# A change to a kernel

A Trainium2 kernel in raw Bass. Each change is traced through the code before it is run; then its result is given, and at the end why.

## The inputs

From the reference program:

~~~python
kernel_name = 'mk_macaron_d1_jaxref_r8_dc1da6'
~~~

The reference program's inputs, by name, type and shape:

~~~text
L0_attn_x: float32 [16, 256, 128]
L0_attn_Wq: float32 [128, 1024]
L0_attn_Wk: float32 [128, 1024]
L0_attn_Wv: float32 [128, 1024]
L0_attn_Wo: float32 [1024, 128]
L0_ffn_Wr: float32 [128, 8]
L0_ffn_br: float32 [8]
L0_ffn_W1: float32 [8, 128, 512]
L0_ffn_b1: float32 [8, 512]
L0_ffn_W2: float32 [8, 512, 128]
L0_ffn_b2: float32 [8, 128]
~~~

## The kernel

This version passes the check below. Parts that the changes do not touch are left out, as marked.

~~~python
from contextlib import ExitStack
import concourse.bass as bass
from concourse import mybir
F32 = mybir.dt.float32
F32R = mybir.dt.float32r
I32 = mybir.dt.int32
U32 = mybir.dt.uint32
ALU = mybir.AluOpType
ACT = mybir.ActivationFunctionType
AX = mybir.AxisListType
P = 128
BATCH, SEQ, D = 16, 256, 128
HEADS, HEAD = 16, 64
EXPERTS, DFF = 8, 512
TILES = BATCH * SEQ // P
QT = SEQ // P
PARTS = 2
PT = TILES // PARTS
NGP = PT + EXPERTS
NG = PARTS * NGP
FC = DFF // P
HALF = HEADS // 2
PAIRS = HALF // 2
EPS = 1e-5
ROW = 4
RING = 4
C_ID, C_LOW, C_ONE = 0, P, 2 * P
C_ROPE = 3 * P
C_DESC = C_ROPE + 4 * QT * HEAD
C_THR = C_DESC + EXPERTS
C_TIX = C_THR + PT
C_ALL = C_TIX + NGP
def constants():
    import numpy as np
    f = np.float32
    c = np.zeros((P, C_ALL), f)
    c[:, C_ID:C_ID + P] = np.eye(P, dtype=f)
    c[:, C_LOW:C_LOW + P] = np.triu(np.ones((P, P), f), 1)
    c[:, C_ONE:C_ONE + P] = 1
    pos = np.arange(SEQ, dtype=f)
    i = np.arange(HEAD // 2, dtype=f)
    cos, sin = [], []
    for s in (1.0, 4.0, 16.0):
        freq = f(1.0) / np.power(f(10000.0 * s), f(2.0) * i / f(HEAD), dtype=f)
        ang = pos[:, None] * freq[None, :]
        cos.append(np.cos(ang))
        sin.append(np.sin(ang))
    cos = np.mean(np.stack(cos), 0, dtype=f)
    sin = np.mean(np.stack(sin), 0, dtype=f)
    scale = f(HEAD) ** f(-0.5)
    for n, (a, b) in enumerate(((cos, cos), (sin, -sin))):
        t = np.concatenate([a, b], 1).reshape(QT, P, HEAD).transpose(1, 0, 2).reshape(P, QT * HEAD)
        at = C_ROPE + n * QT * HEAD
        c[:, at:at + QT * HEAD] = t * scale
        c[:, at + 2 * QT * HEAD:at + 3 * QT * HEAD] = t
    c[:, C_DESC:C_DESC + EXPERTS] = np.arange(EXPERTS, 0, -1)
    c[:, C_THR:C_THR + PT] = P * np.arange(PT)
    c[:, C_TIX:C_TIX + NGP] = np.arange(NGP)
    return c
def macaron_kernel(nc, x, wq, wk, wv, wo, wr, br, w1, b1, w2, b2, consts, out):
    x_t = x.rearrange("b (n p) d -> p (b n) d", p=P)
    out_t = out.rearrange("b (n p) d -> p (b n) d", p=P)
    grouped_x = [nc.dram_tensor(f"grouped_x{k}", [NGP * P, D], F32).ap() for k in range(PARTS)]
    grouped_y = [nc.dram_tensor(f"grouped_y{k}", [NGP * P, D], F32).ap() for k in range(PARTS)]
    with ExitStack() as ctx:
        def sb(name, shape, dt=F32):
            return ctx.enter_context(nc.sbuf_tensor(name, shape, dt))
        def sem(name):
            return ctx.enter_context(nc.semaphore(name))
        bank = [ctx.enter_context(nc.psum_tensor(f"bank{n}", [P, 512], F32)) for n in range(8)]
        con = sb("con", [P, C_ALL])
        X = sb("X", [P, TILES, D])
        XN = sb("XN", [P, TILES, D])
        W1_hi = sb("W1_hi", [P, EXPERTS * DFF], F32R)
        W2 = sb("W2", [P, EXPERTS * FC * D])
        b1_rows = sb("b1_rows", [EXPERTS * FC, P])
        b1_col = sb("b1_col", [P, EXPERTS * FC])
        b2_all = sb("b2_all", [P, EXPERTS * D])
        Wr = sb("Wr", [P, EXPERTS])
        br_all = sb("br_all", [P, EXPERTS])
        zero = sb("zero", [P, D])
        ones = sb("ones", [P, PT * EXPERTS])
        w_raw = sb("w_raw", [P, 6, 512])
        w_hi = sb("w_hi", [P, 6, 512], F32R)
# ... lines 85 to 87 left out
        mv = sb("mv", [P, TILES, 2])
        ln = sb("ln", [P, 6, TILES])
        rstd = ln[:, 5, :]
        XNT = sb("XNT", [P, 2, ROW * P])
        R = sb("R", [P, 8, TILES * EXPERTS])
        small = sb("small", [P, 12, TILES])
        first_le = sb("first_le", [P, PARTS, NGP, EXPERTS - 1])
        expert_f = sb("expert_f", [P, NG])
        expert_of = sb("expert_of", [P, NG], I32)
        place = sb("place", [P, TILES], U32)
        half_gate = sb("half_gate", [P, TILES])
        XG = sb("XG", [P, RING, D])
        XT_hi = sb("XT_hi", [P, 2, P], F32R)
        XT_lo = sb("XT_lo", [P, 2, P], F32R)
        shared = sb("shared", [P, 4 * DFF])
        Hs = shared[:, 0:2 * DFF].rearrange("p (r f) -> p r f", r=2)
        HT = shared[:, 2 * DFF:4 * DFF].rearrange("p (r c t) -> p r c t", r=2, c=FC)
        Y = sb("Y", [P, RING, D])
        xn = sb("xn", [P, QT, D])
        xT_hi = sb("xT_hi", [P, SEQ], F32R)
        xT_lo = sb("xT_lo", [P, SEQ], F32R)
        rot_u = sb("rot_u", [P, 2, 512])
        rot_w = sb("rot_w", [P, 2, 512])
        rot = XN[:, 0:2 * QT * 4, :].rearrange("p (k t c) d -> p k t (c d)", k=2, t=QT)
        qk_hi = sb("qk_hi", [P, 2, PAIRS, 2, SEQ], F32R)
        qk_lo = sb("qk_lo", [P, 2, PAIRS, 2, SEQ], F32R)
        W1_lo = qk_hi[:, :, :, :, :].rearrange("p h j k s -> p (h j k s)")
        V = sb("V", [P, 2, QT, 512])
# ... lines 116 to 118 left out
        E = sb("E", [P, 4, QT, SEQ])
        W1_raw = (E[:, :, :, :].rearrange("p r t s -> p (r t s)"), V[:, :, :, :].rearrange("p h t s -> p (h t s)"))
        W1_HALF = EXPERTS * DFF // 2
        ET = sb("ET", [P, 2, QT * SEQ])
        OT = shared[:, :].rearrange("p (j s) -> p j s", j=HEADS // 2)
        ident = con[:, C_ID:C_ID + P]
        lower = con[:, C_LOW:C_LOW + P]
        ones_sq = con[:, C_ONE:C_ONE + P]
        def table(kind, which, tt):
            at = C_ROPE + ((2 * kind + which) * QT + tt) * HEAD
            return con[:, at:at + HEAD]
        x_in = [sem(f"x_in{n}") for n in range(4)]
        con_in = sem("con_in")
# ... lines 132 to 134 left out
        const_set = sem("const_set")
        zero_fill = sem("zero_fill")
# ... lines 137 to 140 left out
        w_lo_set = sem("w_lo_set")
# ... lines 142 to 146 left out
        def link(eng, ins):
            ins.then_inc(dve_step, 1)
            steps[0] += 1
            eng.wait_ge(dve_step, steps[0])
        class Sems:
            pass
        def ffn_sems(n):
            s = Sems()
            s.var_ready = sem(f"f{n}_var_ready")
            s.sqrt_ready = sem(f"f{n}_sqrt_ready")
            s.normed = sem(f"f{n}_normed")
            s.turned = sem(f"f{n}_turned")
            s.turned_out = sem(f"f{n}_turned_out")
            s.logits = sem(f"f{n}_logits")
            s.shifted = sem(f"f{n}_shifted")
            s.exped = sem(f"f{n}_exped")
            s.onehot = sem(f"f{n}_onehot")
            s.ranked = sem(f"f{n}_ranked")
            s.placed = sem(f"f{n}_placed")
            s.routed = sem(f"f{n}_routed")
            s.scattered = [sem(f"f{n}_scattered{k}") for k in range(PARTS)]
            s.xg_in = [sem(f"f{n}_xg_in{r}") for r in range(RING)]
            s.xt_mm = sem(f"f{n}_xt_mm")
            s.xt_hi_out = sem(f"f{n}_xt_hi_out")
            s.xt_lo_out = sem(f"f{n}_xt_lo_out")
            s.h_mm = sem(f"f{n}_h_mm")
            s.h_out = sem(f"f{n}_h_out")
            s.ht_mm = sem(f"f{n}_ht_mm")
            s.ht_out = sem(f"f{n}_ht_out")
            s.y_mm = sem(f"f{n}_y_mm")
            s.y_out = sem(f"f{n}_y_out")
            s.y_stored = [sem(f"f{n}_y_stored{r}") for r in range(RING)]
            s.gathered = [sem(f"f{n}_gathered{r}") for r in range(TILES // ROW)]
            s.added = sem(f"f{n}_added")
            s.measured = sem(f"f{n}_measured")
            return s
        ffn = [ffn_sems(0), ffn_sems(1)]
        ln2_var = sem("ln2_var")
# ... lines 185 to 193 left out
        turn_mm = sem("turn_mm")
# ... lines 195 to 208 left out
        attn_done = wo_added
        block = ctx.enter_context(nc.Block())
        LOGIT_BANK, X_BANK = 6, (0, 7)
        def ffn_load_store(sp, s):
            def load(part, j, r, free):
                if free is not None:
                    sp.wait_ge(s.xt_mm, free)
                sp.dma_start(XG[:, r, :], grouped_x[part][bass.ds((j - part * NGP) * P, P), :]).then_inc(s.xg_in[r], 16)
            def store(part, j, r):
                sp.wait_ge(s.y_out, j + 1)
                sp.dma_start(grouped_y[part][bass.ds((j - part * NGP) * P, P), :], Y[:, r, :]).then_inc(s.y_stored[r], 16)
            behind = 2 * RING
            for part in range(PARTS):
                sp.wait_ge(s.scattered[part], 16 * PT)
                first = part * NGP // RING
                if part == 0:
                    for j in range(behind):
                        load(0, j, j % RING, j - RING + 1 if j >= RING else None)
                else:
                    with sp.Fori(first, first + behind // RING) as q:
                        for r in range(RING):
                            load(part, q * RING + r, r, q * RING + (r - RING + 1))
                            store(part - 1, q * RING + (r - behind), r)
                with sp.Fori(first + behind // RING, first + NGP // RING) as q:
                    for r in range(RING):
                        load(part, q * RING + r, r, q * RING + (r - RING + 1))
                        store(part, q * RING + (r - behind), r)
            for j in range(NG - behind, NG):
                store(PARTS - 1, j, j % RING)
        def ffn_tensor(pe, s, n):
# ... lines 239 to 251 left out
            def turn_x(j, r, q):
                pe.wait_ge(s.xg_in[r], (q + 1) * 16)
                if not (isinstance(j, int) and j < 2):
                    pe.wait_ge(s.xt_lo_out, j - 1)
                pe.transpose(bank[X_BANK[r % 2]][:, 0:P], XG[:, r, :], ident).then_inc(s.xt_mm, 1)
            experts = [pe.alloc_register(f"f{n}_expert{r}") for r in range(RING)]
            def load_expert(q, r):
                pe.reg_load(experts[r % RING], expert_of[0:1, bass.ds(q * RING + r, 1)])
            def expert(r):
                return pe.snap(experts[r % RING], min_val=0, max_val=EXPERTS - 1)
            def slot(q, r, w1=True, th=True, tx=True, w2=True, ahead=True):
                j, p = q * RING + r, r % 2
                if w1:
# ... lines 265 to 310 left out
        def turn_rows(pe, s, g):
            pe.wait_ge(s.normed, ROW * (g + 1))
            if g >= 2:
                pe.wait_ge(s.turned_out, g - 1)
            for k in range(ROW):
                mm = pe.transpose(bank[g % 2][:, k * P:(k + 1) * P], XN[:, g * ROW + k, :], ident)
            mm.then_inc(s.turned, 1)
        def rank(pe, s, part):
            pe.wait_ge(s.onehot, part + 1)
            cols = slice(part * PT * EXPERTS, (part + 1) * PT * EXPERTS)
            pe.matmul(bank[3][:, cols], lower, R[:, 3, cols], start=True, stop=True)
            pe.matmul(bank[4][:, cols], ones_sq, R[:, 3, cols], start=True, stop=True).then_inc(s.ranked, 1)
        def logits(pe, s, g):
            pe.wait_ge(s.turned_out, g + 1)
# ... lines 325 to 329 left out
        def of_part(part):
            return slice(part * PT, (part + 1) * PT)
        def act_sqrt(act, sl, var_ready, count, sqrt_ready):
            act.wait_ge(var_ready, count)
            act.activation(ln[:, 1, sl], ln[:, 0, sl], ACT.Sqrt).then_inc(sqrt_ready, 1)
        def turned_out(act, s, g):
            act.wait_ge(s.turned, g + 1)
            if g >= 2:
                act.wait_ge(s.logits, g - 1)
            act.activation(XNT[:, g % 2, :], bank[g % 2][:, :], ACT.Copy).then_inc(s.turned_out, 1)
        def ffn_scalar(act, s, n):
            def exps(part):
                cols = slice(part * PT * EXPERTS, (part + 1) * PT * EXPERTS)
                act.wait_ge(s.shifted, part + 1)
                act.activation(R[:, 4, cols], R[:, 1, cols], ACT.Exp).then_inc(s.exped, 1)
            if n == 0:
                act_sqrt(act, of_part(0), s.var_ready, 1, s.sqrt_ready)
                for g in range(PT // ROW):
                    turned_out(act, s, g)
                act_sqrt(act, of_part(1), s.var_ready, 2, s.sqrt_ready)
                act.wait_ge(w1_in, 16 * 2)
                for k in range(2):
                    act.activation(W1_hi[:, k * W1_HALF:(k + 1) * W1_HALF], W1_raw[k], ACT.Copy
                                   ).then_inc(w1_hi_set, 1)
                exps(0)
            else:
                exps(0)
                act_sqrt(act, of_part(1), s.var_ready, 2, s.sqrt_ready)
            for g in range(PT // ROW, TILES // ROW):
                turned_out(act, s, g)
            exps(1)
            def copy_x(j, p):
                act.wait_ge(s.xt_mm, j + 1)
                if not (isinstance(j, int) and j < 2):
                    act.wait_ge(s.h_mm, j - 1)
                act.activation(XT_hi[:, p, :], bank[X_BANK[p]][:, 0:P], ACT.Copy).then_inc(s.xt_hi_out, 1)
            def slot(j, p, xt=True):
                act.wait_ge(s.h_mm, j + 1)
                if not (isinstance(j, int) and j < 2):
                    act.wait_ge(s.ht_mm, j - 1)
                act.activation(Hs[:, p, :], bank[1 + p][:, :], ACT.Copy).then_inc(s.h_out, 1)
                if xt:
                    copy_x(j + 2, p)
            copy_x(0, 0)
            copy_x(1, 1)
            slot(0, 0)
            slot(1, 1)
            with act.Fori(1, NG // 2 - 2) as q:
                for p in range(2):
                    slot(q * 2 + p, p)
            slot(NG - 4, 0)
            if n == 0:
                act_sqrt(act, slice(0, PT - RING), ln2_var, 1, ln2_sqrt)
            slot(NG - 3, 1)
            slot(NG - 2, 0, xt=False)
            slot(NG - 1, 1, xt=False)
        def norm_stats(dve, sl, s_var, s_sqrt, count):
            link(dve, dve.tensor_scalar(ln[:, 0, sl], mv[:, sl, 1], EPS, None, ALU.add))
            dve.drain().then_inc(s_var, 1)
            dve.wait_ge(s_sqrt, count)
            link(dve, dve.reciprocal(ln[:, 2, sl], ln[:, 1, sl]))
            link(dve, dve.tensor_tensor(ln[:, 3, sl], ln[:, 0, sl], ln[:, 2, sl], ALU.mult))
            link(dve, dve.tensor_tensor(ln[:, 4, sl], ln[:, 1, sl], ln[:, 3, sl], ALU.add))
            link(dve, dve.tensor_scalar(ln[:, 3, sl], ln[:, 4, sl], 0.5, None, ALU.mult))
            link(dve, dve.reciprocal(rstd[:, sl], ln[:, 3, sl]))
# ... lines 395 to 400 left out
        def aggregate(dve, tiles):
            for t in tiles:
                ins = dve.bn_aggr(mv[:, t, :], stats[:, t, :])
            link(dve, ins)
        def normalise(dve, s, tiles):
            for t in tiles:
                dve.tensor_scalar(XN[:, t, :], X[:, t, :], mv[:, t, 0:1], rstd[:, t:t + 1],
                                  ALU.subtract, ALU.mult).then_inc(s.normed, 1)
        def split_w1(dve, n):
            dve.wait_ge(w1_in, 16 * 2 * (n + 1))
            dve.wait_ge(w1_hi_set, 2)
            for k in range(2):
                cols = slice(k * W1_HALF, (k + 1) * W1_HALF)
                dve.tensor_tensor(W1_lo[:, cols], W1_raw[k], W1_hi[:, cols].bitcast(F32), ALU.subtract
                                  ).then_inc(w1_lo_set, 1)
        def ffn_vector(dve, s, n):
            if n == 0:
                for part in range(PARTS):
                    row_stats(dve, part)
                    aggregate(dve, range(part * PT, (part + 1) * PT))
                    norm_stats(dve, of_part(part), s.var_ready, s.sqrt_ready, part + 1)
                    normalise(dve, s, range(part * PT, (part + 1) * PT))
                route(dve, s, n, 0)
                split_w1(dve, n)
                route(dve, s, n, 1)
            else:
                dve.wait_ge(wo_added, BATCH)
                for t in range(TILES - QT, TILES):
                    ins = dve.bn_stats(stats[:, t, :], X[:, t, :])
                link(dve, ins)
                aggregate(dve, range(TILES - QT, TILES))
                norm_stats(dve, of_part(1), s.var_ready, s.sqrt_ready, 2)
                normalise(dve, s, range(PT, TILES))
                split_w1(dve, n)
                route(dve, s, n, 1)
            multiply(dve, s, n)
        def route(dve, s, n, part):
# ... lines 438 to 443 left out
            def te(ap):
                return ap.rearrange("p (t e) -> p t e", e=EXPERTS)
            def et(ap):
                return ap.rearrange("p (e t) -> p e t", t=PT)
            def by_tile(v):
                return v.unsqueeze(2).to_broadcast([P, PT, EXPERTS])
# ... lines 450 to 465 left out
            dve.tensor_tensor(te(oh), te(cand), by_tile(cm), ALU.is_equal).then_inc(s.onehot, 1)
            dve.wait_ge(s.ranked, part + 1)
            link(dve, dve.tensor_copy(et(cnt), te(bank[4][:, cols]).rearrange("p t e -> p e t")))
            dve.wait_ge(const_set, 2)
            link(dve, dve.tensor_tensor_scan(inc, ones[:, :], cnt, 0.0, ALU.mult, ALU.add))
            link(dve, dve.tensor_tensor(exc, inc, cnt, ALU.subtract))
            link(dve, dve.tensor_reduce(n_of, et(cnt), AX.X, ALU.add))
# ... lines 473 to 494 left out
            link(dve, dve.tensor_scalar(half_gate[:, sl], gate, 0.5, None, ALU.mult))
        def add_back(dve, s, t):
            row = slice(t, t + 1) if isinstance(t, int) else bass.ds(t, 1)
            dve.scalar_tensor_tensor(out=X[:, row, :].squeeze(1), in0=XN[:, row, :].squeeze(1),
                                     scalar=half_gate[:, row], in1=X[:, row, :].squeeze(1),
                                     op0=ALU.mult, op1=ALU.add).then_inc(s.added, 1)
        def multiply(dve, s, n):
            dve.wait_ge(s.routed, PARTS)
            experts = [dve.alloc_register(f"dve_f{n}_expert{r}") for r in range(RING)]
            def load_expert(q, r):
                dve.reg_load(experts[r % RING], expert_of[0:1, bass.ds(q * RING + r, 1)])
            def expert(r):
                return dve.snap(experts[r % RING], min_val=0, max_val=EXPERTS - 1)
            def relu(q, r, ahead=True):
                j, p = q * RING + r, r % 2
                e = expert(r)
                dve.wait_ge(s.ht_mm, j + 1)
                if not (isinstance(j, int) and j < 2):
                    dve.wait_ge(s.y_mm, j - 1)
                for c in range(FC):
                    ins = dve.tensor_scalar(HT[:, p, c, :], bank[3 + p][:, c * P:(c + 1) * P],
                                            b1_col[:, bass.ds(e * FC + c, 1)], 0.0, ALU.add, ALU.max)
                ins.then_inc(s.ht_out, 1)
                if ahead:
                    load_expert(q, r + 1)
            def x_lo(j, r):
                dve.wait_ge(s.xt_hi_out, j + 1)
                if not (isinstance(j, int) and j < 2):
                    dve.wait_ge(s.h_mm, j - 1)
                dve.tensor_tensor(XT_lo[:, r % 2, :], bank[X_BANK[r % 2]][:, 0:P], XT_hi[:, r % 2, :].bitcast(F32),
                                  ALU.subtract).then_inc(s.xt_lo_out, 1)
            def add_b2(j, r, stores):
                e = expert(r)
                dve.wait_ge(s.y_mm, j + 1)
                if stores is not None:
                    dve.wait_ge(s.y_stored[r], stores * 16)
                dve.tensor_tensor(Y[:, r, :], bank[5 + r % 2][:, 0:D], b2_all[:, bass.ds(e * D, D)],
                                  ALU.add).then_inc(s.y_out, 1)
            load_expert(0, 0)
            for j in range(3):
# ... lines 535 to 539 left out
                    add_b2(j - 1, j - 1, None)
            last = NG // RING - 1
            back = NG // RING - PT // RING
            def turn(q, groups, end=False):
                for r in range(RING):
                    relu(q, r, ahead=not (end and r == RING - 1))
                    if not end or r + 3 < RING:
                        x_lo(q * RING + (r + 3), r + 3)
                    t = (q - back) * RING + r
                    if groups:
                        add_back(dve, s, t)
                    add_b2(q * RING + (r - 1), (r - 1) % RING, q if r else q - 1)
                    if groups:
                        if n == 0:
                            dve.wait_ge(s.added, t + 1)
                            dve.bn_stats(stats[:, bass.ds(t, 1), :].squeeze(1),
                                         X[:, bass.ds(t, 1), :].squeeze(1)).then_inc(s.measured, 1)
            for first, end, groups in ((1, back, ()), (back, back + PT // RING // 2, (0, 1)),
                                       (back + PT // RING // 2, last, (2, 3))):
                for g in groups:
                    dve.wait_ge(s.gathered[g], 16 * ROW)
                with dve.Fori(first, end) as q:
                    turn(q, groups)
            if n == 0:
                dve.wait_ge(s.measured, PT - RING)
                aggregate(dve, range(PT - RING))
                norm_stats(dve, slice(0, PT - RING), ln2_var, ln2_sqrt, 1)
            turn(last, True, end=True)
            add_b2(NG - 1, RING - 1, NG // RING - 1)
        def ffn_gpsimd(pool, s, n):
            for part in range(PARTS):
                pool.wait_ge(s.placed, part + 1)
                if n == 0 and part == 0:
                    pool.wait_ge(zero_fill, 16 * PARTS)
                for t in range(part * PT, (part + 1) * PT):
                    pool.indirect_dma_start(out=grouped_x[part], out_offset=bass.IndirectOffsetOnAxis(ap=place[:, t:t + 1], axis=0),
                                            in_=XN[:, t, :], in_offset=None).then_inc(s.scattered[part], 16)
            if n == 0:
                pool.wait_ge(attn_w_in, 16 * 7)
                pool.tensor_copy(w_hi[:, :, :], w_raw[:, :, :]).then_inc(w_hi_set, 1)
                pool.wait_ge(w_hi_set, 1)
                pool.tensor_tensor(w_lo[:, :, :], w_raw[:, :, :], w_hi[:, :, :].bitcast(F32),
                                   ALU.subtract).then_inc(w_lo_set, 1)
            results_stored(pool, s, 0)
            for t in range(PT):
                gather(pool, s, t)
            if n == 1:
                results_stored(pool, s, 1)
                for t in range(PT, TILES):
                    gather(pool, s, t)
        def results_stored(pool, s, part):
            for r in range(RING):
                pool.wait_ge(s.y_stored[r], 16 * (part + 1) * (NGP // RING))
            pool.wait_ge(s.scattered[part], 16 * PT)
        def gather(pool, s, t):
            pool.indirect_dma_start(out=XN[:, t, :], out_offset=None, in_=grouped_y[t // PT],
                                    in_offset=bass.IndirectOffsetOnAxis(ap=place[:, t:t + 1], axis=0)
                                    ).then_inc(s.gathered[t // ROW], 16)
        WO_BANK, LAST_WO_BANK, TX_BANK, QK_BANK = 6, 7, 0, 6
        FIRST_QK_BANK = (4, 5, 6)
        ACT_PROBS = (0, 8, 10)
        REST_AT = 1 + PT // 4
        V_AT = ((4, 5), (6, 7))
        PROB_LAG, TURN_LAG, PV_LAG = 2, 3, 4
        def behind(b, h, lag):
            return (b - 1, h - lag + HEADS) if h < lag else (b, h - lag)
        def pe_turn_x(pe, b, first=False):
# ... lines 607 to 629 left out
        def pe_turn_qk(pe, n, half, j, wo_before=None, at=QK_BANK):
# ... lines 631 to 641 left out
        def pe_scores(pe, b, h, first=False):
# ... lines 643 to 655 left out
        def pe_turn_e(pe, b, h, first=False):
# ... lines 657 to 668 left out
        def pe_pv(pe, b, h, first=False):
# ... lines 670 to 680 left out
        def pe_wo(pe, b, b_prev, last=False):
# ... lines 682 to 689 left out
        def pe_batch(pe, b, first=False, last=False):
# ... lines 691 to 739 left out
        def act_hi(act, n, half, j, at=QK_BANK):
            act.wait_ge(turn_mm, 4 * n + j + 1)
            act.activation(qk_hi[:, half, j, :, :], bank[at][:, :].rearrange("p (k s) -> p k s", k=2),
                           ACT.Copy).then_inc(qk_hi_set, 1)
        def act_v(act, n, half, t):
            act.wait_ge(proj_mm, 6 * n + 5 + t)
            act.activation(V[:, half, t, :], bank[t % 2][:, :], ACT.Copy).then_inc(v_set, 1)
        def act_x_hi(act, b):
            act.wait_ge(xT_mm, b + 1)
            act.activation(xT_hi[:, :], bank[TX_BANK][:, 0:SEQ], ACT.Copy).then_inc(xT_hi_set, 1)
        def act_ot(act, b, j, first=False):
            act.wait_ge(pv_mm, HEADS * b + 2 * j + 2)
            if not first:
                act.wait_ge(wo_mm, b)
            act.activation(OT[:, j, :], bank[7][:, 0:SEQ], ACT.Copy).then_inc(ot_set, 1)
        def act_et(act, b, h, first=False):
            act.wait_ge(et_mm, HEADS * b + h + 1)
            if not first:
                act.wait_ge(pv_mm, HEADS * b + h - 1)
            act.activation(ET[:, h % 2, :], bank[4 + h % 2][:, :], ACT.Copy).then_inc(et_set, 1)
        def act_exp(act, b, h, first=False):
# ... lines 761 to 772 left out
        def act_batch(act, b, first=False, last=False):
# ... lines 774 to 822 left out
        def dve_xn(dve, b, first=False):
# ... lines 824 to 831 left out
        def dve_x_lo(dve, b):
            dve.wait_ge(xT_hi_set, b + 1)
            dve.tensor_tensor(xT_lo[:, :], bank[TX_BANK][:, 0:SEQ], xT_hi[:, :].bitcast(F32),
                              ALU.subtract).then_inc(xT_lo_set, 1)
        def dve_rope(dve, n, half, m, first=False):
# ... lines 837 to 849 left out
        def dve_lo(dve, n, half, j, at=QK_BANK):
            dve.wait_ge(qk_hi_set, 4 * n + j + 1)
            dve.tensor_tensor(qk_lo[:, half, j, :, :], bank[at][:, :].rearrange("p (k s) -> p k s", k=2),
                              qk_hi[:, half, j, :, :].bitcast(F32), ALU.subtract).then_inc(qk_lo_set, 1)
        def dve_max(dve, b, h):
            dve.wait_ge(score_mm, HEADS * b + h + 1)
            dve.tensor_reduce(negmax[:, h % 2, :], bank[2 + h % 2][:, :].rearrange("p (t s) -> p t s", t=QT),
                              AX.X, ALU.max, negate=True).then_inc(max_set, 1)
# ... lines 858 to 866 left out
        def dve_wo(dve, b, last=False):
# ... lines 868 to 876 left out
        def dve_batch(dve, b, first=False, last=False, rest=False):
            for half in range(2):
# ... lines 879 to 881 left out
                for i in range(HALF):
# ... lines 883 to 903 left out
                        dve.wait_ge(ffn[1].measured, PT)
                        aggregate(dve, range(PT))
                        norm_stats(dve, of_part(0), ffn[1].var_ready, ffn[1].sqrt_ready, 1)
                    if last and half == 1 and i == 2:
                        dve.wait_ge(turn_mm, 4 * 2 * BATCH)
                    if last and half == 1 and 2 <= i < 2 + PT // ROW:
                        normalise(dve, ffn[1], range((i - 2) * ROW, (i - 1) * ROW))
                    if half == 1 and i >= 4 and rest:
                        t = PT + (b - 1) * 4 + (i - 4)
                        add_back(dve, ffn[0], t)
                        dve.wait_ge(ffn[0].added, t + 1)
                        dve.bn_stats(stats[:, bass.ds(t, 1), :].squeeze(1),
                                     X[:, bass.ds(t, 1), :].squeeze(1)).then_inc(ffn[0].measured, 1)
        def attention_vector(dve):
            dve_xn(dve, 0, first=True)
            dve_x_lo(dve, 0)
            for m in range(4):
                dve_rope(dve, 0, 0, m, first=True)
            for j in range(PAIRS - 2):
                dve_lo(dve, 0, 0, j, at=FIRST_QK_BANK[j])
            dve_batch(dve, 0, first=True)
            for g in range(PT // ROW, TILES // ROW):
                dve.wait_ge(ffn[0].gathered[g], 16 * ROW)
            with dve.Fori(1, REST_AT) as b:
                dve_batch(dve, b, rest=True)
            dve.wait_ge(ffn[0].measured, TILES)
            aggregate(dve, range(PT - RING, TILES))
            norm_stats(dve, slice(PT - RING, TILES), ln2_var, ln2_sqrt, 2)
            with dve.Fori(REST_AT, BATCH - 1) as b:
                dve_batch(dve, b)
            dve_batch(dve, BATCH - 1, last=True)
            for h in range(HEADS - PROB_LAG, HEADS):
                dve_prob(dve, BATCH - 1, h)
            dve.wait_ge(ffn[1].measured, TILES - QT)
            route(dve, ffn[1], 1, 0)
            aggregate(dve, range(PT, TILES - QT))
            dve_wo(dve, BATCH - 1, last=True)
            dve.wait_ge(wo_added, BATCH)
        def pool_rot(pool, n, m):
            pool.wait_ge(rope_w, 4 * n + m + 1)
            if m == 0 and not (isinstance(n, int) and n == 0):
                pool.wait_ge(turn_mm, 4 * n)
            pool.tensor_tensor(rot[:, m // QT, m % QT, :], rot_u[:, m % 2, :], rot_w[:, m % 2, :],
                               ALU.add).then_inc(rot_set, 1)
        def attention_gpsimd(pool):
            pool.wait_ge(ffn[0].added, PT)
            for m in range(4):
                pool_rot(pool, 0, m)
            results_stored(pool, ffn[0], 1)
            for n in range(1, 3):
                for m in range(4):
                    pool_rot(pool, n, m)
                for t in range(PT + (n - 1) * PT // 2, PT + n * PT // 2):
                    gather(pool, ffn[0], t)
            with pool.Fori(3, 2 * BATCH) as n:
                for m in range(4):
                    pool_rot(pool, n, m)
        def load_w1(sp):
            for k in range(2):
                sp.dma_start(W1_raw[k].rearrange("p (e f) -> p e f", e=EXPERTS // 2),
                             w1[k * EXPERTS // 2:(k + 1) * EXPERTS // 2].rearrange("e p f -> p e f")).then_inc(w1_in, 16)
        @block.sync
        def _(sp):
            sp.dma_start(con[:, :], consts).then_inc(con_in, 16)
            for g in range(4):
                sp.dma_start(X[:, 8 * g:8 * g + 8, :], x_t[:, 8 * g:8 * g + 8, :]).then_inc(x_in[g], 16)
            sp.dma_start(Wr[:, :], wr).then_inc(small_in, 16)
            sp.dma_start(br_all[:, :], br.rearrange("(a e) -> a e", a=1).to_broadcast([P, EXPERTS])).then_inc(small_in, 16)
            sp.dma_start(b1_rows[:, :], b1.rearrange("e (c p) -> (e c) p", p=P)).then_inc(small_in, 16)
            sp.dma_start(b2_all[:, :], b2.rearrange("(a e) d -> a (e d)", a=1).to_broadcast([P, EXPERTS * D])
                         ).then_inc(small_in, 16)
            sp.wait_ge(const_set, 1)
            for k in range(PARTS):
                sp.dma_start(grouped_x[k].rearrange("(n p) d -> p n d", p=P),
                             zero[:, :].unsqueeze(1).to_broadcast([P, NGP, D])).then_inc(zero_fill, 16)
            load_w1(sp)
            sp.dma_start(W2[:, :].rearrange("p (e c d) -> p e c d", e=EXPERTS, c=FC),
                         w2.rearrange("e (c p) d -> p e c d", p=P)).then_inc(ffn_w_in, 16)
            for k, w in enumerate((wq, wk, wv)):
                for half in range(2):
                    sp.dma_start(w_raw[:, 2 * k + half, :], w[:, 512 * half:512 * half + 512]).then_inc(attn_w_in, 16)
            sp.dma_start(Wo[:, :, :], wo.rearrange("(j p) d -> p j d", p=P)).then_inc(attn_w_in, 16)
            ffn_load_store(sp, ffn[0])
            sp.wait_ge(pv_mm, HEADS * BATCH)
            load_w1(sp)
            ffn_load_store(sp, ffn[1])
            for g in range(TILES // ROW):
                sp.wait_ge(ffn[1].added, ROW * (g + 1))
                sp.dma_start(out_t[:, ROW * g:ROW * g + ROW, :], X[:, ROW * g:ROW * g + ROW, :]).then_inc(out_done, 16)
            sp.wait_ge(out_done, 16 * (TILES // ROW))
        @block.tensor
        def _(pe):
            pe.wait_ge(con_in, 16)
            ffn_tensor(pe, ffn[0], 0)
            attention_tensor(pe)
            ffn_tensor(pe, ffn[1], 1)
        @block.scalar
        def _(act):
            ffn_scalar(act, ffn[0], 0)
            attention_scalar(act)
            ffn_scalar(act, ffn[1], 1)
        @block.vector
        def _(dve):
            dve.memset(zero[:, :], 0.0).then_inc(const_set, 1)
            dve.memset(ones[:, :], 1.0).then_inc(const_set, 1)
            ffn_vector(dve, ffn[0], 0)
            attention_vector(dve)
            ffn_vector(dve, ffn[1], 1)
            for t in range(PT, TILES):
                if t % ROW == 0:
                    dve.wait_ge(ffn[1].gathered[t // ROW], 16 * ROW)
                add_back(dve, ffn[1], t)
        @block.gpsimd
        def _(pool):
            ffn_gpsimd(pool, ffn[0], 0)
            attention_gpsimd(pool)
            ffn_gpsimd(pool, ffn[1], 1)
def even_odd(w):
    return w.reshape(D, HEADS, HEAD // 2, 2).transpose(0, 1, 3, 2).reshape(D, HEADS * HEAD)
def kernel(L0_attn_x, L0_attn_Wq, L0_attn_Wk, L0_attn_Wv, L0_attn_Wo, L0_ffn_Wr, L0_ffn_br, L0_ffn_W1, L0_ffn_b1,
# ... lines 1024 to 1035 left out
    args = [nc.dram_tensor(name, a.shape, mybir.dt.from_np(a.dtype), kind="ExternalInput").ap()
            for name, a in arrays.items()]
    out = nc.dram_tensor("out_0", (BATCH, SEQ, D), F32, kind="ExternalOutput").ap()
# ... lines 1039 to 1042 left out
~~~

## The check

Each version is built for the chip and then run in the instruction-level simulator with its race detector on. The run must end, and the outputs must be finite and agree with the reference within bounds. A version can fail by a data race, a semaphore race, a deadlock, NaN or inf, wrong values, a read of memory that it has not written, or a refusal by the build. The simulator fills memory that was never written with NaN and refuses most reads of bytes that still belong to an earlier tile. The race detector takes semaphore waits and drains, with what follows from them, as order. Queue order serves between TensorE's matmuls and transposes, except in the row-tile case below; on another engine it does not order a compute instruction's write after an earlier compute instruction's read, whatever the distance. It also counts as data races, when nothing orders them, two engines on one PSUM bank and 32-partition quadrant, reads included; two matmuls from different row tiles of one tiling mode into one bank and quadrant; and two Pool instructions in which different Q7 cores both read or both write the same 16 partitions, the cores being counted from each operand's start partition. A wait on an engine's compute instruction covers its earlier compute instructions. Most reads of SBUF or PSUM bytes last written under another tensor's name are refused, padding included.

## Change 1, to the kernel above

~~~diff
--- before.py
+++ after.py
@@ -29,7 +29,8 @@
 C_DESC = C_ROPE + 4 * QT * HEAD
 C_THR = C_DESC + EXPERTS
 C_TIX = C_THR + PT
-C_ALL = C_TIX + NGP
+C_TOKEN = C_TIX + NGP
+C_ALL = C_TOKEN + PT + 1
 def constants():
     import numpy as np
     f = np.float32
@@ -56,11 +57,14 @@
     c[:, C_DESC:C_DESC + EXPERTS] = np.arange(EXPERTS, 0, -1)
     c[:, C_THR:C_THR + PT] = P * np.arange(PT)
     c[:, C_TIX:C_TIX + NGP] = np.arange(NGP)
+    c[:, C_TOKEN:C_TOKEN + PT + 1] = P * np.arange(PT + 1)[None, :] + np.arange(P)[:, None]
     return c
 def macaron_kernel(nc, x, wq, wk, wv, wo, wr, br, w1, b1, w2, b2, consts, out):
     x_t = x.rearrange("b (n p) d -> p (b n) d", p=P)
     out_t = out.rearrange("b (n p) d -> p (b n) d", p=P)
-    grouped_x = [nc.dram_tensor(f"grouped_x{k}", [NGP * P, D], F32).ap() for k in range(PARTS)]
+    WIDTH = (D, D + 1)
+    grouped_x = [nc.dram_tensor(f"grouped_x{k}", [NGP * P, WIDTH[k]], F32).ap() for k in range(PARTS)]
+    results = nc.dram_tensor("results", [(PT + 1) * P, D], F32).ap()
     grouped_y = [nc.dram_tensor(f"grouped_y{k}", [NGP * P, D], F32).ap() for k in range(PARTS)]
     with ExitStack() as ctx:
         def sb(name, shape, dt=F32):
@@ -70,7 +74,7 @@
         bank = [ctx.enter_context(nc.psum_tensor(f"bank{n}", [P, 512], F32)) for n in range(8)]
         con = sb("con", [P, C_ALL])
         X = sb("X", [P, TILES, D])
-        XN = sb("XN", [P, TILES, D])
+        XN = sb("XN", [P, TILES, D + 1])
         W1_hi = sb("W1_hi", [P, EXPERTS * DFF], F32R)
         W2 = sb("W2", [P, EXPERTS * FC * D])
         b1_rows = sb("b1_rows", [EXPERTS * FC, P])
@@ -78,7 +82,7 @@
         b2_all = sb("b2_all", [P, EXPERTS * D])
         Wr = sb("Wr", [P, EXPERTS])
         br_all = sb("br_all", [P, EXPERTS])
-        zero = sb("zero", [P, D])
+        blank = sb("blank", [P, D + 1])
         ones = sb("ones", [P, PT * EXPERTS])
         w_raw = sb("w_raw", [P, 6, 512])
         w_hi = sb("w_hi", [P, 6, 512], F32R)
@@ -91,24 +95,26 @@
         XNT = sb("XNT", [P, 2, ROW * P])
         R = sb("R", [P, 8, TILES * EXPERTS])
         small = sb("small", [P, 12, TILES])
-        first_le = sb("first_le", [P, PARTS, NGP, EXPERTS - 1])
         expert_f = sb("expert_f", [P, NG])
         expert_of = sb("expert_of", [P, NG], I32)
         place = sb("place", [P, TILES], U32)
         half_gate = sb("half_gate", [P, TILES])
-        XG = sb("XG", [P, RING, D])
+        XG = sb("XG", [P, RING, D + 1])
+        token = sb("token", [P, NGP + 1], U32)
         XT_hi = sb("XT_hi", [P, 2, P], F32R)
         XT_lo = sb("XT_lo", [P, 2, P], F32R)
         shared = sb("shared", [P, 4 * DFF])
         Hs = shared[:, 0:2 * DFF].rearrange("p (r f) -> p r f", r=2)
         HT = shared[:, 2 * DFF:4 * DFF].rearrange("p (r c t) -> p r c t", r=2, c=FC)
         Y = sb("Y", [P, RING, D])
+        first_le = Y[:, :, :].rearrange("p r d -> p (r d)")[:, 0:PARTS * NGP * (EXPERTS - 1)].rearrange(
+            "p (k n e) -> p k n e", k=PARTS, e=EXPERTS - 1)
         xn = sb("xn", [P, QT, D])
         xT_hi = sb("xT_hi", [P, SEQ], F32R)
         xT_lo = sb("xT_lo", [P, SEQ], F32R)
         rot_u = sb("rot_u", [P, 2, 512])
         rot_w = sb("rot_w", [P, 2, 512])
-        rot = XN[:, 0:2 * QT * 4, :].rearrange("p (k t c) d -> p k t (c d)", k=2, t=QT)
+        rot = w_raw[:, 0:2 * QT, :].rearrange("p (k t) c -> p k t c", k=2)
         qk_hi = sb("qk_hi", [P, 2, PAIRS, 2, SEQ], F32R)
         qk_lo = sb("qk_lo", [P, 2, PAIRS, 2, SEQ], F32R)
         W1_lo = qk_hi[:, :, :, :, :].rearrange("p h j k s -> p (h j k s)")
@@ -178,6 +184,7 @@
             s.y_stored = [sem(f"f{n}_y_stored{r}") for r in range(RING)]
             s.gathered = [sem(f"f{n}_gathered{r}") for r in range(TILES // ROW)]
             s.added = sem(f"f{n}_added")
+            s.token_set = sem(f"f{n}_token_set")
             s.measured = sem(f"f{n}_measured")
             return s
         ffn = [ffn_sems(0), ffn_sems(1)]
@@ -209,26 +216,27 @@
         attn_done = wo_added
         block = ctx.enter_context(nc.Block())
         LOGIT_BANK, X_BANK = 6, (0, 7)
-        def ffn_load_store(sp, s):
+        def ffn_load_store(sp, s, n):
             def load(part, j, r, free):
-                if free is not None:
+                if n == 1 and part == 1 and not (isinstance(j, int) and j < NGP + RING):
+                    sp.wait_ge(s.token_set, free - (NGP - 1))
+                elif free is not None:
                     sp.wait_ge(s.xt_mm, free)
-                sp.dma_start(XG[:, r, :], grouped_x[part][bass.ds((j - part * NGP) * P, P), :]).then_inc(s.xg_in[r], 16)
+                sp.dma_start(XG[:, r, 0:WIDTH[part]], grouped_x[part][bass.ds((j - part * NGP) * P, P), :]
+                             ).then_inc(s.xg_in[r], 16)
             def store(part, j, r):
+                if n == 1 and part == 1:
+                    return
                 sp.wait_ge(s.y_out, j + 1)
                 sp.dma_start(grouped_y[part][bass.ds((j - part * NGP) * P, P), :], Y[:, r, :]).then_inc(s.y_stored[r], 16)
             behind = 2 * RING
             for part in range(PARTS):
                 sp.wait_ge(s.scattered[part], 16 * PT)
+                for j in range(part * NGP, part * NGP + behind):
+                    load(part, j, j % RING, j - RING + 1 if j >= RING else None)
+                    if part == 1:
+                        store(0, j - behind, j % RING)
                 first = part * NGP // RING
-                if part == 0:
-                    for j in range(behind):
-                        load(0, j, j % RING, j - RING + 1 if j >= RING else None)
-                else:
-                    with sp.Fori(first, first + behind // RING) as q:
-                        for r in range(RING):
-                            load(part, q * RING + r, r, q * RING + (r - RING + 1))
-                            store(part - 1, q * RING + (r - behind), r)
                 with sp.Fori(first + behind // RING, first + NGP // RING) as q:
                     for r in range(RING):
                         load(part, q * RING + r, r, q * RING + (r - RING + 1))
@@ -253,7 +261,7 @@
                 pe.wait_ge(s.xg_in[r], (q + 1) * 16)
                 if not (isinstance(j, int) and j < 2):
                     pe.wait_ge(s.xt_lo_out, j - 1)
-                pe.transpose(bank[X_BANK[r % 2]][:, 0:P], XG[:, r, :], ident).then_inc(s.xt_mm, 1)
+                pe.transpose(bank[X_BANK[r % 2]][:, 0:P], XG[:, r, 0:D], ident).then_inc(s.xt_mm, 1)
             experts = [pe.alloc_register(f"f{n}_expert{r}") for r in range(RING)]
             def load_expert(q, r):
                 pe.reg_load(experts[r % RING], expert_of[0:1, bass.ds(q * RING + r, 1)])
@@ -313,7 +321,7 @@
             if g >= 2:
                 pe.wait_ge(s.turned_out, g - 1)
             for k in range(ROW):
-                mm = pe.transpose(bank[g % 2][:, k * P:(k + 1) * P], XN[:, g * ROW + k, :], ident)
+                mm = pe.transpose(bank[g % 2][:, k * P:(k + 1) * P], XN[:, g * ROW + k, 0:D], ident)
             mm.then_inc(s.turned, 1)
         def rank(pe, s, part):
             pe.wait_ge(s.onehot, part + 1)
@@ -404,7 +412,7 @@
             link(dve, ins)
         def normalise(dve, s, tiles):
             for t in tiles:
-                dve.tensor_scalar(XN[:, t, :], X[:, t, :], mv[:, t, 0:1], rstd[:, t:t + 1],
+                dve.tensor_scalar(XN[:, t, 0:D], X[:, t, :], mv[:, t, 0:1], rstd[:, t:t + 1],
                                   ALU.subtract, ALU.mult).then_inc(s.normed, 1)
         def split_w1(dve, n):
             dve.wait_ge(w1_in, 16 * 2 * (n + 1))
@@ -466,7 +474,7 @@
             dve.tensor_tensor(te(oh), te(cand), by_tile(cm), ALU.is_equal).then_inc(s.onehot, 1)
             dve.wait_ge(s.ranked, part + 1)
             link(dve, dve.tensor_copy(et(cnt), te(bank[4][:, cols]).rearrange("p t e -> p e t")))
-            dve.wait_ge(const_set, 2)
+            dve.wait_ge(const_set, 4)
             link(dve, dve.tensor_tensor_scan(inc, ones[:, :], cnt, 0.0, ALU.mult, ALU.add))
             link(dve, dve.tensor_tensor(exc, inc, cnt, ALU.subtract))
             link(dve, dve.tensor_reduce(n_of, et(cnt), AX.X, ALU.add))
@@ -495,7 +503,7 @@
             link(dve, dve.tensor_scalar(half_gate[:, sl], gate, 0.5, None, ALU.mult))
         def add_back(dve, s, t):
             row = slice(t, t + 1) if isinstance(t, int) else bass.ds(t, 1)
-            dve.scalar_tensor_tensor(out=X[:, row, :].squeeze(1), in0=XN[:, row, :].squeeze(1),
+            dve.scalar_tensor_tensor(out=X[:, row, :].squeeze(1), in0=XN[:, row, 0:D].squeeze(1),
                                      scalar=half_gate[:, row], in1=X[:, row, :].squeeze(1),
                                      op0=ALU.mult, op1=ALU.add).then_inc(s.added, 1)
         def multiply(dve, s, n):
@@ -517,8 +525,11 @@
                 ins.then_inc(s.ht_out, 1)
                 if ahead:
                     load_expert(q, r + 1)
-            def x_lo(j, r):
+            def x_lo(j, r, tokens=False):
                 dve.wait_ge(s.xt_hi_out, j + 1)
+                if tokens:
+                    dve.tensor_copy(token[:, bass.ds(j - (NGP - 1), 1)], XG[:, r % RING, D:D + 1]
+                                    ).then_inc(s.token_set, 1)
                 if not (isinstance(j, int) and j < 2):
                     dve.wait_ge(s.h_mm, j - 1)
                 dve.tensor_tensor(XT_lo[:, r % 2, :], bank[X_BANK[r % 2]][:, 0:P], XT_hi[:, r % 2, :].bitcast(F32),
@@ -540,11 +551,11 @@
                     add_b2(j - 1, j - 1, None)
             last = NG // RING - 1
             back = NG // RING - PT // RING
-            def turn(q, groups, end=False):
+            def turn(q, groups, end=False, tokens=False):
                 for r in range(RING):
                     relu(q, r, ahead=not (end and r == RING - 1))
                     if not end or r + 3 < RING:
-                        x_lo(q * RING + (r + 3), r + 3)
+                        x_lo(q * RING + (r + 3), r + 3, tokens)
                     t = (q - back) * RING + r
                     if groups:
                         add_back(dve, s, t)
@@ -554,26 +565,30 @@
                             dve.wait_ge(s.added, t + 1)
                             dve.bn_stats(stats[:, bass.ds(t, 1), :].squeeze(1),
                                          X[:, bass.ds(t, 1), :].squeeze(1)).then_inc(s.measured, 1)
-            for first, end, groups in ((1, back, ()), (back, back + PT // RING // 2, (0, 1)),
-                                       (back + PT // RING // 2, last, (2, 3))):
+            half_back = back + PT // RING // 2
+            ranges = ((back, half_back, (0, 1)), (half_back, last, (2, 3)))
+            if n == 0:
+                ranges = ((1, back, ()),) + ranges
+            else:
+                ranges = ((1, NGP // RING - 1, ()), (NGP // RING - 1, back, ())) + ranges
+            for first, end, groups in ranges:
                 for g in groups:
                     dve.wait_ge(s.gathered[g], 16 * ROW)
                 with dve.Fori(first, end) as q:
-                    turn(q, groups)
+                    turn(q, groups, tokens=n == 1 and first >= NGP // RING - 1)
             if n == 0:
                 dve.wait_ge(s.measured, PT - RING)
                 aggregate(dve, range(PT - RING))
                 norm_stats(dve, slice(0, PT - RING), ln2_var, ln2_sqrt, 1)
-            turn(last, True, end=True)
+            turn(last, True, end=True, tokens=n == 1)
             add_b2(NG - 1, RING - 1, NG // RING - 1)
         def ffn_gpsimd(pool, s, n):
             for part in range(PARTS):
                 pool.wait_ge(s.placed, part + 1)
-                if n == 0 and part == 0:
-                    pool.wait_ge(zero_fill, 16 * PARTS)
+                pool.wait_ge(zero_fill, 16 * (PARTS if n == 0 else PARTS + 1))
                 for t in range(part * PT, (part + 1) * PT):
                     pool.indirect_dma_start(out=grouped_x[part], out_offset=bass.IndirectOffsetOnAxis(ap=place[:, t:t + 1], axis=0),
-                                            in_=XN[:, t, :], in_offset=None).then_inc(s.scattered[part], 16)
+                                            in_=XN[:, t, 0:WIDTH[part]], in_offset=None).then_inc(s.scattered[part], 16)
             if n == 0:
                 pool.wait_ge(attn_w_in, 16 * 7)
                 pool.tensor_copy(w_hi[:, :, :], w_raw[:, :, :]).then_inc(w_hi_set, 1)
@@ -581,18 +596,22 @@
                 pool.tensor_tensor(w_lo[:, :, :], w_raw[:, :, :], w_hi[:, :, :].bitcast(F32),
                                    ALU.subtract).then_inc(w_lo_set, 1)
             results_stored(pool, s, 0)
-            for t in range(PT):
+            for t in range(PT if n == 0 else ROW):
                 gather(pool, s, t)
             if n == 1:
-                results_stored(pool, s, 1)
-                for t in range(PT, TILES):
-                    gather(pool, s, t)
+                for k in range(NGP):
+                    pool.wait_ge(s.y_out, NGP + k + 1)
+                    pool.wait_ge(s.token_set, k + 2)
+                    pool.indirect_dma_start(out=results, out_offset=bass.IndirectOffsetOnAxis(ap=token[:, k + 1:k + 2], axis=0),
+                                            in_=Y[:, k % RING, :], in_offset=None).then_inc(s.y_stored[k % RING], 16)
+                    if ROW + k < PT:
+                        gather(pool, s, ROW + k)
         def results_stored(pool, s, part):
             for r in range(RING):
                 pool.wait_ge(s.y_stored[r], 16 * (part + 1) * (NGP // RING))
             pool.wait_ge(s.scattered[part], 16 * PT)
         def gather(pool, s, t):
-            pool.indirect_dma_start(out=XN[:, t, :], out_offset=None, in_=grouped_y[t // PT],
+            pool.indirect_dma_start(out=XN[:, t, 0:D], out_offset=None, in_=grouped_y[t // PT],
                                     in_offset=bass.IndirectOffsetOnAxis(ap=place[:, t:t + 1], axis=0)
                                     ).then_inc(s.gathered[t // ROW], 16)
         WO_BANK, LAST_WO_BANK, TX_BANK, QK_BANK = 6, 7, 0, 6
@@ -904,8 +923,6 @@
                         dve.wait_ge(ffn[1].measured, PT)
                         aggregate(dve, range(PT))
                         norm_stats(dve, of_part(0), ffn[1].var_ready, ffn[1].sqrt_ready, 1)
-                    if last and half == 1 and i == 2:
-                        dve.wait_ge(turn_mm, 4 * 2 * BATCH)
                     if last and half == 1 and 2 <= i < 2 + PT // ROW:
                         normalise(dve, ffn[1], range((i - 2) * ROW, (i - 1) * ROW))
                     if half == 1 and i >= 4 and rest:
@@ -946,7 +963,7 @@
             pool.tensor_tensor(rot[:, m // QT, m % QT, :], rot_u[:, m % 2, :], rot_w[:, m % 2, :],
                                ALU.add).then_inc(rot_set, 1)
         def attention_gpsimd(pool):
-            pool.wait_ge(ffn[0].added, PT)
+            pool.wait_ge(w_lo_set, 1)
             for m in range(4):
                 pool_rot(pool, 0, m)
             results_stored(pool, ffn[0], 1)
@@ -958,6 +975,9 @@
             with pool.Fori(3, 2 * BATCH) as n:
                 for m in range(4):
                     pool_rot(pool, n, m)
+        def blank_rows(sp, k):
+            sp.dma_start(grouped_x[k].rearrange("(n p) d -> p n d", p=P),
+                         blank[:, 0:WIDTH[k]].unsqueeze(1).to_broadcast([P, NGP, WIDTH[k]])).then_inc(zero_fill, 16)
         def load_w1(sp):
             for k in range(2):
                 sp.dma_start(W1_raw[k].rearrange("p (e f) -> p e f", e=EXPERTS // 2),
@@ -972,10 +992,9 @@
             sp.dma_start(b1_rows[:, :], b1.rearrange("e (c p) -> (e c) p", p=P)).then_inc(small_in, 16)
             sp.dma_start(b2_all[:, :], b2.rearrange("(a e) d -> a (e d)", a=1).to_broadcast([P, EXPERTS * D])
                          ).then_inc(small_in, 16)
-            sp.wait_ge(const_set, 1)
+            sp.wait_ge(const_set, 2)
             for k in range(PARTS):
-                sp.dma_start(grouped_x[k].rearrange("(n p) d -> p n d", p=P),
-                             zero[:, :].unsqueeze(1).to_broadcast([P, NGP, D])).then_inc(zero_fill, 16)
+                blank_rows(sp, k)
             load_w1(sp)
             sp.dma_start(W2[:, :].rearrange("p (e c d) -> p e c d", e=EXPERTS, c=FC),
                          w2.rearrange("e (c p) d -> p e c d", p=P)).then_inc(ffn_w_in, 16)
@@ -983,10 +1002,17 @@
                 for half in range(2):
                     sp.dma_start(w_raw[:, 2 * k + half, :], w[:, 512 * half:512 * half + 512]).then_inc(attn_w_in, 16)
             sp.dma_start(Wo[:, :, :], wo.rearrange("(j p) d -> p j d", p=P)).then_inc(attn_w_in, 16)
-            ffn_load_store(sp, ffn[0])
+            ffn_load_store(sp, ffn[0], 0)
+            blank_rows(sp, 1)
             sp.wait_ge(pv_mm, HEADS * BATCH)
             load_w1(sp)
-            ffn_load_store(sp, ffn[1])
+            ffn_load_store(sp, ffn[1], 1)
+            for r in range(RING):
+                sp.wait_ge(ffn[1].y_stored[r], 16 * (NG // RING))
+            for g in range(PT // ROW, TILES // ROW):
+                sp.dma_start(XN[:, ROW * g:ROW * g + ROW, 0:D],
+                             results[P * (ROW * g - PT):P * (ROW * g - PT + ROW), :].rearrange("(n p) d -> p n d", p=P)
+                             ).then_inc(ffn[1].gathered[g], 16)
             for g in range(TILES // ROW):
                 sp.wait_ge(ffn[1].added, ROW * (g + 1))
                 sp.dma_start(out_t[:, ROW * g:ROW * g + ROW, :], X[:, ROW * g:ROW * g + ROW, :]).then_inc(out_done, 16)
@@ -1004,14 +1030,17 @@
             ffn_scalar(act, ffn[1], 1)
         @block.vector
         def _(dve):
-            dve.memset(zero[:, :], 0.0).then_inc(const_set, 1)
+            dve.memset(blank[:, 0:D], 0.0).then_inc(const_set, 1)
+            dve.wait_ge(con_in, 16)
+            dve.tensor_copy(blank[:, D:D + 1], con[:, C_TOKEN + PT:C_TOKEN + PT + 1]).then_inc(const_set, 1)
+            dve.tensor_copy(XN[:, PT:TILES, D], con[:, C_TOKEN:C_TOKEN + PT]).then_inc(const_set, 1)
             dve.memset(ones[:, :], 1.0).then_inc(const_set, 1)
             ffn_vector(dve, ffn[0], 0)
             attention_vector(dve)
             ffn_vector(dve, ffn[1], 1)
             for t in range(PT, TILES):
                 if t % ROW == 0:
-                    dve.wait_ge(ffn[1].gathered[t // ROW], 16 * ROW)
+                    dve.wait_ge(ffn[1].gathered[t // ROW], 16)
                 add_back(dve, ffn[1], t)
         @block.gpsimd
         def _(pool):
~~~

### Trace

**Step 1, the hunks in order.** Sizes: TILES 32, PT 16, NGP 24, NG 48, RING 4, ROW 4, PARTS 2.
- Constants: `C_TOKEN` adds 17 columns, value 128·i + p.
- DRAM: `grouped_x[1]` becomes 129 wide; `results` is new, 17·128 rows.
- SBUF: `XN`, `XG` get a column D; `zero` becomes `blank`; `token` [P, 25] U32 is new; `first_le` becomes a view of `Y`; `rot` becomes a view of `w_raw`.
- Semaphore `token_set`.
- `ffn_load_store`: second layer waits on `token_set` for part 1 loads from j = 28, and skips part 1 stores; a loop is unrolled.
- Slices `0:D` on transposes, `normalise`, `add_back`, `gather`.
- `const_set` wait goes from 2 to 4.
- `x_lo` copies `XG[:, r % RING, D:D+1]` into `token`; `turn` ranges split for n = 1.
- `ffn_gpsimd`: `zero_fill` waits, scatter from `Y` into `results` by `token`, gathers interleaved.
- A `turn_mm` wait is removed; `attention_gpsimd` waits on `w_lo_set` instead of `added`.
- Sync: `blank_rows`, refill of part 1, and loads of `results` into `XN`.
- Vector: new initial writes; the last `gathered` wait is 16.

**Step 2, space and views.** `XN` grows 128 bytes per partition, `XG` 16, `token` 100, `con` 68, `blank` 4; `first_le` gives back 2·24·7·4 = 1344. The view needs 336 floats of the 512 in `Y`. Space shrinks.

**Step 3, does `first_le` in `Y` collide with stores?** Route for the second layer's part 0 runs at the end of attention. The vector engine has by then waited on `ffn[0].gathered[4..7]`, and those gathers follow `results_stored(pool, ffn[0], 1)`, which waits for 16·2·6 on every `y_stored[r]`. All first-layer stores are complete. Later writes of `Y` follow `dve.wait_ge(s.routed, PARTS)`. The lines of route that touch the view are left out, so nothing more is claimed.

**Step 4, `rot` in `w_raw`.** The last printed reader of `w_raw` is the pool subtraction that increments `w_lo_set`; `pool.wait_ge(w_lo_set, 1)` precedes the first `pool_rot`. The removed `added` wait and `turn_mm` wait protected `XN` rows 0 to 15 from sharing with `rot`, and that sharing is gone. `normalise` still follows the `ffn[0].added` waits that cover the old reads of those rows.

**Step 5, who writes column D first?** `XN[:, 16:32, D]` is written before `ones`, and route waits `const_set` 4 before `placed`, so the scatters see it. Part 0 uses width 128 only. `blank` is complete at `const_set` 2, which sync awaits. For the second layer `blank_rows(sp, 1)` follows the last store, whose `y_out` 48 implies that all part 1 loads landed; the scatters wait `zero_fill` 48. First-layer waits of 32 cannot be met by the third increment, which depends on those scatters.

**Step 6, token indices.** With tokens on, `turn(q)` runs for q = 5 to 11, and `x_lo` gets j = 4q + r + 3. First trip q = 5, r = 0: j = 23, slot 3, token column 0. Next r = 1: j = 24, slot 0, column 1. Middle q = 8, r = 1: j = 36, slot 0, column 13. Last q = 11, r = 0: j = 47, column 24. So 25 copies in 25 columns, in bounds. Column 0 belongs to a part 0 group and is never used, but its source `XG[:, 3, D]` is read. It was written by a first-layer load of part 1, so it is not unwritten memory.

**Step 7, is that read ordered with the next load of slot 3?** The next second-layer load to touch `XG[:, 3, D]` is j = 27, width 129. In `load`, the test `j < NGP + RING` is 27 < 28, so the new wait is skipped and `sp.wait_ge(s.xt_mm, free)` applies with free = 27 − 4 + 1 = 24. That orders the load after the transpose of group 23 only.

The copy for j = 23 waits `xt_hi_out` 24, which itself comes after `xt_mm` 24. The load and the copy therefore both follow that transpose, with nothing yet between them.

Could another wait on the sync queue cover it? Before load 27 the unrolled loop issued load 24, store 16, load 25, store 17, load 26, store 18. The strongest wait is `y_out` 19, that is `add_b2` of 18. In `turn`, `add_b2(18)` sits at q = 4, r = 3, together with `x_lo(22)`. The copy for 23 is at q = 5, r = 0, after it. `y_out` 20, which would cover it, is awaited by store 19, issued after load 27. `scattered[1]` comes from pool scatters and does not depend on this copy. The PE's `turn_x(23)` waits `xt_lo_out` 22, also earlier than the copy.

So the vector read of `XG[:, 3, 128]` and the DMA write of the same bytes are unordered. The value is unused, but the access is real. Finding: a data race, on every schedule.

**Step 8, loads 28 onward.** Load 28 waits `token_set` 25 − 23 = 2, meaning copies 23 and 24 are done; load 31 waits 5. These match the slots. Loads 24, 25 and 26 reuse slots 0, 1, 2, where no token copy of groups 20 to 22 occurs. Only slot 3 is exposed.

**Step 9, the scatters into `results`.** Blank rows carry token 2048 + p, unique inside one DMA. Across DMAs they repeat: at most 16 + 7 = 23 groups hold tokens, so group 23 is wholly padding, and partly filled groups before it write some of the same rows. Scatter k waits `y_out` 25 + k, and `add_b2` waits `y_stored` of the group four earlier, so k follows k − 4 but not k − 1 to k − 3. The Trainium skill's DMA page says two DMAs on one queue or engine are not ordered without the completion semaphore. Neighbouring padding writes are thus a second unordered pair; rows at 2048 and above are never read back, so values survive.

**Step 10, deadlock.** Load 28 needs copy 24 (q = 5, r = 1), preceded by `add_b2(19)`, which needs store 15, issued in the part 0 loop. Load 31 needs copy 27, behind `add_b2(22)`, which needs store 18, issued. `gathered[1]` is needed at q = 8, and its last gather follows `y_out` 28 at q = 7. Group 3's last gather follows `y_out` 36 at q = 9, before q = 10. No cycle appears.

**Step 11, the tail.** Sync waits 16·12 on each `y_stored[r]`, then reads rows 0 to 2047 of `results`, all written by real tokens; each `gathered[g]` gets one 16, which the final loop awaits. Values look right.

**Step 12, forecast.** Values and progress hold. The certain fault is the column D read for group 23 against load 27, which the race detector should report; the padding rows of `results` are a further, later candidate. A data race is expected.

Verdict before the run: it fails with a data race (chance of passing: 8 in 100).

### Result

The version failed with a data race.

~~~text
RaceCondition: Single-core race (core 0)
READ(XG) without proper synchronization with prior op WRITE(XG) that updates f1_xg_in3 to 112, but this READ only waited on f1_xg_in3 >= 96. The prior op is SDMA packets on HWDGE queue of SP (qSPDynamicHW) engines 0,1,2,3,4,5,6,7,8,9,10,11,12,13,14,15 (#166 on engine 0).
Prior Instruction I-460 :  SP DMACopy wait:S[f1_xt_mm]>=24 out=[dt.float32@XG_set+387:[[516, 128], [1, 129]]] in=[dt.float32@grouped_x1_set+49536:[[129, 128], [1, 129]]] queue=qSPDynamicHW mode=Copy oob_is_err=True cce_op=AluOpType.bypass single_packet=False ant_dge_precooked=True  update:S[f1_xg_in3]+=16
Current Instruction I-7864 : DVE TensorCopy out=[dt.uint32@token_set:R[DVE_tmp_7869][[25, 128], [1, 1]]] in=[dt.float32@XG_set+515:[[516, 128], [1, 1]]]  update:S[f1_token_set]++1
~~~

## Trying a fix

Step 7 found it: I-460 is load 27 into `XG[:, 3, :]`, released by `f1_xt_mm` 24; I-7864 is copy 23 reading element 515, column D of slot 3. A repair can hold load 27 for `token_set` 1; the bound `NGP + RING` exempts it.

~~~diff
--- before.py
+++ after.py
@@ -219,5 +219,5 @@
         def ffn_load_store(sp, s, n):
             def load(part, j, r, free):
-                if n == 1 and part == 1 and not (isinstance(j, int) and j < NGP + RING):
+                if n == 1 and part == 1 and not (isinstance(j, int) and j < NGP + RING - 1):
                     sp.wait_ge(s.token_set, free - (NGP - 1))
                 elif free is not None:
~~~

Load 27 now waits for `token_set` 24 − 23 = 1, the end of copy 23, which itself follows `xt_hi_out` 24 and so the transpose. Copy 23 needs only loads and stores issued before load 27, so no deadlock should arise. Loads 24 to 26 keep their old wait, and no space changes. The remaining risk is the hidden pair of step 9, unordered writes of padding rows in `results`, if the detector follows the indirect addresses. Chance of passing: 76 in 100.

The patched version stopped with an error in the simulator.

~~~text
RuntimeError: Attempt to update semaphore #188 f1_y_stored0 in software dma but it must start at 0 and instead its value is 96
~~~

### A second try, on top of the first

The run gives no verdict against the first cause: the build and run now reach another fault of change 1, which the race had hidden. `f1_y_stored0` stands at 96, the six part 0 stores of slot 0 issued by sync at 16 each, when the first Pool scatter, k = 0, names it in `then_inc(s.y_stored[k % RING], 16)`. A software DMA needs a semaphore that starts at 0. All four slots share the slip, so the scatters need four semaphores of their own. `add_b2` must then hold the old count at 96 and wait for `stores` − 6 scatters. Group 27, at q = 7, r = 0, needs 0 of them, so a range starts at 7. Sync waits for six per slot. Step 9's unordered padding writes are mended too, by waiting for the preceding scatter.

~~~diff
--- before.py
+++ after.py
@@ -189,4 +189,5 @@
             return s
         ffn = [ffn_sems(0), ffn_sems(1)]
+        result_stored = [sem(f"result_stored{r}") for r in range(RING)]
         ln2_var = sem("ln2_var")
         ln2_sqrt = sem("ln2_sqrt")
@@ -535,9 +536,11 @@
                 dve.tensor_tensor(XT_lo[:, r % 2, :], bank[X_BANK[r % 2]][:, 0:P], XT_hi[:, r % 2, :].bitcast(F32),
                                   ALU.subtract).then_inc(s.xt_lo_out, 1)
-            def add_b2(j, r, stores):
+            def add_b2(j, r, stores, scattered=False):
                 e = expert(r)
                 dve.wait_ge(s.y_mm, j + 1)
                 if stores is not None:
-                    dve.wait_ge(s.y_stored[r], stores * 16)
+                    dve.wait_ge(s.y_stored[r], 16 * (NGP // RING) if scattered else stores * 16)
+                    if scattered:
+                        dve.wait_ge(result_stored[r], (stores - NGP // RING) * 16)
                 dve.tensor_tensor(Y[:, r, :], bank[5 + r % 2][:, 0:D], b2_all[:, bass.ds(e * D, D)],
                                   ALU.add).then_inc(s.y_out, 1)
@@ -552,5 +555,5 @@
             last = NG // RING - 1
             back = NG // RING - PT // RING
-            def turn(q, groups, end=False, tokens=False):
+            def turn(q, groups, end=False, tokens=False, scattered=False):
                 for r in range(RING):
                     relu(q, r, ahead=not (end and r == RING - 1))
@@ -560,5 +563,5 @@
                     if groups:
                         add_back(dve, s, t)
-                    add_b2(q * RING + (r - 1), (r - 1) % RING, q if r else q - 1)
+                    add_b2(q * RING + (r - 1), (r - 1) % RING, q if r else q - 1, scattered)
                     if groups:
                         if n == 0:
@@ -571,16 +574,18 @@
                 ranges = ((1, back, ()),) + ranges
             else:
-                ranges = ((1, NGP // RING - 1, ()), (NGP // RING - 1, back, ())) + ranges
+                ranges = ((1, NGP // RING - 1, ()), (NGP // RING - 1, NGP // RING + 1, ()),
+                          (NGP // RING + 1, back, ())) + ranges
             for first, end, groups in ranges:
                 for g in groups:
                     dve.wait_ge(s.gathered[g], 16 * ROW)
                 with dve.Fori(first, end) as q:
-                    turn(q, groups, tokens=n == 1 and first >= NGP // RING - 1)
+                    turn(q, groups, tokens=n == 1 and first >= NGP // RING - 1,
+                         scattered=n == 1 and first > NGP // RING)
             if n == 0:
                 dve.wait_ge(s.measured, PT - RING)
                 aggregate(dve, range(PT - RING))
                 norm_stats(dve, slice(0, PT - RING), ln2_var, ln2_sqrt, 1)
-            turn(last, True, end=True, tokens=n == 1)
-            add_b2(NG - 1, RING - 1, NG // RING - 1)
+            turn(last, True, end=True, tokens=n == 1, scattered=n == 1)
+            add_b2(NG - 1, RING - 1, NG // RING - 1, n == 1)
         def ffn_gpsimd(pool, s, n):
             for part in range(PARTS):
@@ -603,6 +608,8 @@
                     pool.wait_ge(s.y_out, NGP + k + 1)
                     pool.wait_ge(s.token_set, k + 2)
+                    if k:
+                        pool.wait_ge(result_stored[(k - 1) % RING], 16 * ((k - 1) // RING + 1))
                     pool.indirect_dma_start(out=results, out_offset=bass.IndirectOffsetOnAxis(ap=token[:, k + 1:k + 2], axis=0),
-                                            in_=Y[:, k % RING, :], in_offset=None).then_inc(s.y_stored[k % RING], 16)
+                                            in_=Y[:, k % RING, :], in_offset=None).then_inc(result_stored[k % RING], 16)
                     if ROW + k < PT:
                         gather(pool, s, ROW + k)
@@ -1009,5 +1016,5 @@
             ffn_load_store(sp, ffn[1], 1)
             for r in range(RING):
-                sp.wait_ge(ffn[1].y_stored[r], 16 * (NG // RING))
+                sp.wait_ge(result_stored[r], 16 * (NGP // RING))
             for g in range(PT // ROW, TILES // ROW):
                 sp.dma_start(XN[:, ROW * g:ROW * g + ROW, 0:D],
~~~

The four new semaphores start at 0 and only Pool scatters raise them, so the refusal should go. Group 28 waits for 96 stores' counts and one scatter of slot 0; group 47 waits for five of slot 3, and sync for all six. Waiting for the preceding scatter adds no cycle, since that scatter is already issued. Four more semaphores and one more loop are the new risks; the total likely stays within the 256 on the core, of which some are reserved. Padding writes are now ordered as well. Chance of passing: 84 in 100.

The patched version passed the check.

The run confirms that, with both patches, the version ends without a race, a refusal or wrong values; it was not run on a chip. The bound and the new semaphores cure the two reported faults. The chain of scatters adds more order than the values need: it gives up overlap among all 24, full groups included, to order padding rows that nothing reads. Distinct padding indices in `blank` and `results` would be another place. No run tested the chain alone.

## Why change 1 failed

The rule for the first fault comes from the check: waits, with what follows from them, give order, and likely timing does not. Before the change `XG` had one reader, the transpose, so `sp.wait_ge(s.xt_mm, free)` covered every reuse of a slot within a layer. The token copy is a second reader, with a semaphore of its own.

The second rule comes from the simulator's refusal, and the Trainium skill's DMA page has it too, without the word software: a semaphore must be 0 at its first software DMA use. Here it is applied to the first software DMA on it, after hardware DMAs had raised it. Before the change only sync's stores raised `y_stored`, while Pool's scatters and gathers had `scattered` and `gathered`.

On a chip the read of column D could take the number that the first layer left there or the one that load 27 brings, but it lands in `token[:, 0]`, while the scatters use `token[:, k + 1:k + 2]`. By the code that race harms no result. What a chip does with the shared semaphore was not run.

The trace in hindsight. Step 7 decided the first result, and the message bears out its load, its copy and its wait; that `y_out` 19 is the strongest other wait follows from the code, not from the message. Step 3 left the route's own use of `first_le` to left-out lines.

The trace did not look at which kind of DMA raises a semaphore. Step 11 counts 16·12 on each `y_stored[r]`, which is right as arithmetic, but half of that comes from sync's stores and half from Pool's scatters. Step 12's forecast that progress holds therefore missed the refusal, which the race had hidden.

Step 9's second candidate, padding rows shared between scatters, was never reported. The first try stopped at the refusal, and the patched version orders the scatters, so no run isolates it. The pass bears on step 10's deadlock search only for the patched version, which has other semaphores and more waits.

To carry over. When a new reader takes a column of a ring buffer, check the slot's reuse wait at the first copied group as well as the steady loop: here the threshold was one group too late, and the unused first copy was still an unordered read. When stores move to another engine, check also which DMAs have already raised their semaphore: a count that adds up can still be refused.
